# A change to a kernel

A Trainium2 kernel in raw Bass. Each change is traced through the code before it is run; then its result is given, and at the end why.

## The inputs

From the reference program:

~~~python
kernel_name = 'mk_conv_seq_d2_conv_nchw512_8b27bb'
~~~

The reference program's inputs, by name, type and shape:

~~~text
x: float32 [1, 512, 64, 64]
L0_conv_gn_w: float32 [512]
L0_conv_gn_b: float32 [512]
L0_conv_wq: float32 [512, 512]
L0_conv_bq: float32 [512]
L0_conv_wk: float32 [512, 512]
L0_conv_bk: float32 [512]
L0_conv_wv: float32 [512, 512]
L0_conv_bv: float32 [512]
L0_conv_wo: float32 [512, 512]
L0_conv_bo: float32 [512]
L1_conv_w_qkv: float32 [1536, 512]
L1_conv_w_dw: float32 [1536, 1, 5, 5]
L1_conv_w_pw: float32 [192, 8, 8]
L1_conv_w_proj: float32 [512, 1024]
L1_conv_bn_gamma: float32 [512]
L1_conv_bn_beta: float32 [512]
~~~

## The kernel

This version passes the check below. Parts that the changes do not touch are left out, as marked.

~~~python
from contextlib import ExitStack
import concourse.bass as bass
from concourse import mybir
F32 = mybir.dt.float32
F32R = mybir.dt.float32r
ALU = mybir.AluOpType
ACT = mybir.ActivationFunctionType
AX = mybir.AxisListType
P = 128
C = 512
IMG = 64
N = IMG * IMG
KC = C // P
BANK = 512
CHUNKS = N // BANK
# ... lines 16 to 18 left out
HD = C // HEADS
# ... lines 20 to 23 left out
class Scratch:
    def __init__(self, nc):
        self.qh = nc.dram_tensor("scratch_qh", (C, N), F32, kind="Internal").ap()
        self.ql = nc.dram_tensor("scratch_ql", (C, N), F32, kind="Internal").ap()
# ... lines 28 to 34 stand in the diff
def stage_qkv(nc, x, chan, wqT, wkT, wvT, bv, group_mean, scr, v_tok):
    with ExitStack() as ctx:
        def sb(name, shape, dt=F32):
            return ctx.enter_context(nc.sbuf_tensor(name, shape, dt))
        def sem(name):
            return ctx.enter_context(nc.semaphore(name))
        xs = sb("a_x", [P, KC, N])
# ... lines 42 to 58 left out
        ps = [ctx.enter_context(nc.psum_tensor(f"a_ps{i}", [P, BANK], F32)) for i in range(8)]
# ... lines 60 to 75 left out
        stored = [sem(f"a_stored_{r}") for r in "qk"]
        TILES = 12
        block = ctx.enter_context(nc.Block())
        @block.sync
        def _(sp):
# ... lines 81 to 87 left out
            with sp.Fori(0, CHUNKS // 2) as i:
                for b in range(2):
                    n = i * 2 + b
                    for r, (hi_d, lo_d) in enumerate(((scr.qh, scr.ql), (scr.kh, scr.kl))):
                        sp.wait_ge(low_done, done(n * 8 + 4 * r + 4))
                        for dst, src in ((hi_d, high), (lo_d, low)):
                            sp.dma_start(
                                dst.rearrange("(k p) n -> p k n", p=P)[:, :, bass.ds(n * BANK, BANK)],
                                src[:, r, :, :].bitcast(F32)).then_inc(stored[r], 16)
# ... lines 97 to 99 left out
        def _(dve):
# ... lines 101 to 142 left out
            for at in (slice(0, BANK), slice(BANK, N)):
                for k in range(KC):
                    dve.tensor_scalar(xs[:, k, at], xs[:, k, at], aff[:, 0, 0, k:k + 1],
                                      aff[:, 0, 1, k:k + 1], ALU.mult, ALU.add).then_inc(qn_ready, 1)
            with dve.Fori(0, CHUNKS // 2) as i:
                for b in range(2):
                    n = i * 2 + b
                    for m in range(8):
# ... lines 151 to 153 left out
                        if t == 0:
                            dve.wait_ge(stored[r], done(n * 32))
                        bias = par[:, t, 2 + r:3 + r]
# ... lines 157 to 159 left out
                    for t in range(4):
                        g = b * TILES + 8 + t
                        dve.wait_ge(mm_done, done(n * TILES + 8 + t + 1))
# ... lines 163 to 165 left out
        def _(act):
# ... lines 167 to 173 left out
            def normalise(n, b):
                for k in range(KC):
                    last = act.activation(vn[:, b, k, :], xs[:, k, bass.ds(n * BANK, BANK)], ACT.Identity,
                                          bias=aff[:, 1, 1, k:k + 1], scale=aff[:, 1, 0, k:k + 1])
                last.then_inc(vn_ready, 1)
            def pair(i, final):
                for b in range(2):
                    n = i * 2 + b
                    if not (final and b == 1):
                        act.wait_ge(qn_ready, 2 * KC)
                        act.wait_ge(mm_done, done(n * TILES))
                        normalise(n + 1, 1 - b)
                    for m in range(8):
                        r, t = m // 4, m % 4
                        g = b * TILES + m
                        act.wait_ge(mm_done, done(n * TILES + m + 1))
                        if t == 0:
                            act.wait_ge(stored[r], done(n * 32))
                            act.wait_ge(low_done, done(n * 8))
                        act.activation(high[:, r, t, :], ps[g % 8][:], ACT.Identity,
                                       bias=par[:, t, 2 + r:3 + r]).then_inc(high_done, 1)
# ... lines 195 to 235 left out
def stage_attention(nc, x, scr, v_tok, x1, x_in, ident_d):
# ... lines 237 to 259 left out
    with ExitStack() as ctx:
        def sb(name, shape, dt=F32):
            return ctx.enter_context(nc.sbuf_tensor(name, shape, dt))
        def pb(name, shape):
            return ctx.enter_context(nc.psum_tensor(name, shape, F32))
        def sem(name):
            return ctx.enter_context(nc.semaphore(name))
# ... lines 267 to 303 left out
        den_stored = sem("b_den_stored")
# ... lines 305 to 340 left out
        def _(sp):
# ... lines 342 to 344 left out
            def load_k(head, par):
                for row, name in ((0, "kh"), (HD, "kl"), (2 * HD, "kh")):
                    sp.dma_start(kst[row:row + HD, par, :].bitcast(F32), heads[name][head]).then_inc(k_in[par], 16)
# ... lines 348 to 351 left out
            def load_shift(u, b):
                sp.wait_ge(shift_low, done(u + 1))
                for half, row in ((0, mhigh), (1, mlow)):
                    sp.dma_start(qst[SUMS + half:SUMS + half + 1, b, :].bitcast(F32).rearrange(
                        "o (t j) -> o t j", j=P),
                        row[:].bitcast(F32)).then_inc(shift_in, 16)
# ... lines 358 to 378 left out
            def turn(i, first, final):
                for u, head, par, c in units(i):
                    place = par * UNITS + c
                    if not (first and place == 0):
                        store(u - 1, head if c else head - 1, (c - 1) % UNITS)
                    sp.wait_ge(scored, done(u * HS))
                    if not (final and place + 3 >= TURN):
                        load_q(i * HEADS_PER_TURN + (place + 3) // UNITS, (place + 3) % UNITS, (place + 3) % QBUF)
                    if c == 0 and not (first and par == 0) and not (final and par == 1):
                        load_k(head + 1, 1 - par)
                    if final and 2 <= place < 6:
                        load_x(place - 2)
                    if not (final and place == TURN - 1):
                        load_shift(u + 1, (place + 1) % QBUF)
# ... lines 393 to 420 left out
        def _(pe):
# ... lines 422 to 438 left out
            def times_v(u, head, par, c, pair):
# ... lines 440 to 444 left out
                for half in range(2):
                    for odd in range(2):
                        kt = 2 * pair + odd
                        row = (half * 2 + odd) * HD
                        mm = pe.matmul(pout[row:row + HD, :], vst[:, par, kt, :],
# ... lines 450 to 452 left out
            def denominators(u, o):
# ... lines 454 to 456 left out
                for half in range(2):
                    for s in range(2):
                        row = (half * 2 + s) * HD
                        mm = pe.matmul(pden[row:row + 1, :], ones[:],
# ... lines 461 to 472 left out
            def turn(i, first, final):
                for u, head, par, c in units(i):
                    place = par * UNITS + c
                    behind = not (first and place == 0)
                    pe.wait_ge(shift_in, done((u + 1) * 32))
                    for pair in range(PAIRS):
                        ahead, products = max_part(pair)
                        target = place + ahead
                        if final and target >= TURN:
                            products = ()
                        t_par, t_buf = target // UNITS % 2, target % QBUF
                        if pair == PAIRS - EARLY and products:
                            pe.wait_ge(q_in[t_buf], done((i * (TURN // QBUF) + target // QBUF + 1) * 48))
                            if target % UNITS == 0:
                                pe.wait_ge(k_in[t_par], done((i + target // TURN + 1) * 48))
                        for part in range(4):
                            scores(u, 4 * pair + part, par, place % QBUF)
                            for m in products[part:part + 1] if part < 3 else ():
                                max_product(u + ahead, m, t_par, t_buf)
                        if pair % 2:
                            for old in (pair - 3, pair - 2):
                                if old >= 0:
                                    times_v(u, head, par, c, old)
                                elif behind:
                                    times_v(u - 1, head, par if c else 1 - par, (c - 1) % UNITS, PAIRS + old)
                        if pair % (OCT // 2) == OCT // 2 - 1:
                            o = pair // (OCT // 2)
                            if o:
                                denominators(u, o - 1)
                            elif behind:
                                denominators(u - 1, OCTS - 1)
                        for m in products[3:]:
                            max_product(u + ahead, m, t_par, t_buf)
                        if pair == PAIRS - EARLY and not (final and place == TURN - 1):
                            transpose_shift(u + 1)
# ... lines 508 to 515 left out
        def _(act):
            def read_out(u):
                act.wait_ge(times_v_done, done((u + 1) * PAIRS))
                act.wait_ge(out_stored, done(u * 32))
                act.activation(outn[:], pout[:], ACT.Copy).then_inc(out_read, 1)
            def read_den(u):
                act.wait_ge(den_done, done((u + 1) * OCTS))
                act.wait_ge(den_stored, done(u * 32))
                act.activation(outd[:], pden[:], ACT.Copy).then_inc(den_read, 1)
# ... lines 525 to 529 left out
            def copy_v(head, par):
                act.activation(vst[:, par, :, :], v_tok[:, :, bass.ds(head * HD, HD)],
                               ACT.Copy).then_inc(v_in, 1)
# ... lines 533 to 553 left out
            def turn(i, first, final):
                for u, head, par, c in units(i):
                    place = par * UNITS + c
                    unit(u, head, par, c, not (first and place == 0),
                         c == 1 and not (final and par == HEADS_PER_TURN - 1), not (final and place == TURN - 1))
# ... lines 559 to 567 left out
        def _(dve):
# ... lines 569 to 576 left out
            def low_shift(u):
                dve.wait_ge(shift_high, done(u + 1))
                dve.wait_ge(shift_in, done(u * 32))
                dve.scalar_tensor_tensor(mlow[:], pmax[max_bank(T_AT)][0:QT, 0:P], -1.0, mhigh[:].bitcast(F32),
                                         ALU.mult, ALU.subtract).then_inc(shift_low, 1)
# ... lines 582 to 597 left out
            def turn(i, final):
                for u, head, par, c in units(i):
                    place = par * UNITS + c
                    for pair in range(PAIRS):
                        ahead, products = max_part(pair)
                        if final and place + ahead >= TURN:
                            products = ()
                        shift = not (final and place == TURN - 1)
                        if pair == PAIRS - EARLY and shift:
                            top(u + 1, (place + 1) % 2)
                        for n in range(PER_PAIR):
                            if n == PER_PAIR - 1 and pair % (OCT // 2) == OCT // 2 - 1:
                                o = pair // (OCT // 2)
                                add(u * OCTS + o, o % 2)
                            if products:
                                read_max(u + ahead, products[n], (place + ahead) % 2)
                            if n == 0 and pair == PAIRS - EARLY + 1 and shift:
                                low_shift(u + 1)
# ... lines 616 to 618 left out
def stage_output(nc, x1, x_in, chan_o, woT, ident_d, scr):
    R2 = 0.5 ** 0.5
    RING = 3
    WIDE = N // 2
    with ExitStack() as ctx:
        def sb(name, shape, dt=F32):
            return ctx.enter_context(nc.sbuf_tensor(name, shape, dt))
        def pb(name):
            return ctx.enter_context(nc.psum_tensor(name, [P, BANK], F32))
        def sem(name):
            return ctx.enter_context(nc.semaphore(name))
# ... lines 630 to 639 left out
        dens = sb("c_dens", [P, 2, BANK])
# ... lines 641 to 646 left out
        den_in = sem("c_den_in")
        ident_in = sem("c_ident_in")
        w_in = sem("c_w_in")
        att_in = [sem(f"c_att_in{r}") for r in range(RING)]
# ... lines 651 to 666 left out
        def _(sp):
            for s in range(2):
                sp.dma_start(dens[:, s, :], scr.att_den[:, s, :].rearrange("h (a n) -> h a n", n=BANK)).then_inc(den_in, 16)
            sp.dma_start(ident[:], ident_d).then_inc(ident_in, 16)
            for n in range(CHUNKS):
                r, at = n % RING, slice(n * BANK, (n + 1) * BANK)
                if n >= RING:
                    sp.wait_ge(att_low, n - RING + 1)
# ... lines 675 to 681 left out
        def _(pe):
# ... lines 683 to 693 left out
            for n in range(CHUNKS):
                if n + 1 < CHUNKS:
                    lay_out(n + 1)
                for t in range(KC):
# ... lines 698 to 707 left out
                    for k in range(KC):
                        mm = pe.matmul(pout[t][:], w_hi[:, k, t * P:(t + 1) * P], att_lo[:, n % 2, k, :],
                                       start=False, stop=(k == KC - 1))
                    mm.then_inc(mm_done, 1)
        @block.scalar
        def _(act):
            act.wait_ge(ident_in, 16)
            rows = ident[:].rearrange("p (h n) -> p n h", n=CHUNKS)
            for n in range(CHUNKS):
                act.activation(sel[:, n, :, :], rows[:, n, :].unsqueeze(2).to_broadcast([P, HEADS, HD]),
                               ACT.Copy).then_inc(selected, 1)
            act.wait_ge(w_in, 32)
            act.activation(w_hi[:], w[:], ACT.Copy).then_inc(w_high, 1)
# ... lines 721 to 723 left out
            def scale(half):
                for k in range(KC):
                    at = x1[:, k, half * WIDE:(half + 1) * WIDE]
                    act.activation(at, at, ACT.Identity, bias=bor[:, k:k + 1], scale=R2).then_inc(scaled, 1)
            scale(0)
            for n in range(CHUNKS):
# ... lines 730 to 732 left out
                act.activation(att_hi[:, n % 2, :, :], att[:, n % RING, :, :], ACT.Copy).then_inc(att_high, 1)
# ... lines 734 to 736 left out
        def _(dve):
            def quotients(n):
                r = n % RING
                dve.wait_ge(att_in[r], (n // RING + 1) * 32)
                dve.tensor_tensor(att[:, r, :, :], att[:, r, :, :], odd[:, r, :, :], ALU.add).then_inc(joined, 1)
                dve.wait_ge(joined, n + 1)
                for k in range(KC):
                    dve.wait_ge(spread, n * KC + k + 1)
                    dve.tensor_tensor(att[:, r, k, :], att[:, r, k, :], pinv[k][:], ALU.mult).then_inc(divided, 1)
# ... lines 746 to 751 left out
            dve.wait_ge(den_in, 32)
            dve.tensor_tensor(dens[:, 0, :], dens[:, 0, :], dens[:, 1, :], ALU.add).then_inc(chain, 1)
            dve.wait_ge(chain, 1)
            dve.reciprocal(inv[:], dens[:, 0, :]).then_inc(chain, 1)
# ... lines 756 to 763 left out
            for n in range(CHUNKS):
# ... lines 765 to 768 left out
                for t in range(KC):
# ... lines 770 to 773 left out
                    dve.scalar_tensor_tensor(at, pout[t][:], R2, at, ALU.mult, ALU.add).then_inc(added, 1)
GH = 8
ROLES = 3
GROUPS = C // P
# ... lines 778 to 780 left out
HPG = P // GH
EPS_ATT = 1e-15
def stage_linear(nc, w_all, dw_all, pw_all, mask_d, heads_d, ident_d, scr, x1):
    ALONE = 4
    SUPER = CHUNKS - ALONE
    TILES = GROUPS * ROLES
# ... lines 787 to 795 stand in the diff
        return i // CHUNKS % ROLES
    def chunk_of(kind, i):
        return i % CHUNKS if kind == "c" else (i + SUPER) % CHUNKS
    def main_step(kind, i):
        return i if kind == "c" else i + CHUNKS
    STEPS = LAST + CHUNKS + LAG[Q] + 2
    PIECES = [(kind, i) for i in range(LAST) for kind in "xc"]
    posts_at = {s: {kind: [i for k, i in PIECES if k == kind and main_step(k, i) + LAG[role_of(i)] == s]
                    for kind in "xc"} for s in range(STEPS)}
    times_at = {s: [(k, i) for k, i in PIECES if role_of(i) == V and main_step(k, i) + 2 == s]
                for s in range(STEPS)}
    number, before, latest = {}, {}, {}
# ... lines 808 to 824 stand in the diff
        return 0 if kind == "c" else 1
    with ExitStack() as ctx:
        def sb(name, shape, dt=F32):
            return ctx.enter_context(nc.sbuf_tensor(name, shape, dt))
        def pb(name):
            return ctx.enter_context(nc.psum_tensor(name, [P, BANK], F32))
        def sem(name):
            return ctx.enter_context(nc.semaphore(name))
# ... lines 833 to 839 stand in the diff
        dsum = sb("d_dsum", [P, 2, ALONE * BANK])
        piece = {kind: sb(f"d_piece_{kind}", [P, RING, BANK]) for kind in "cx"}
        tk = sb("d_tk", [P, 2 * CHUNKS * SUB, P])
# ... lines 843 to 851 stand in the diff
        ident = sb("d_ident", [P, P])
        pmain, pvk = pb("d_pmain"), pb("d_pvk")
        pdw = [pb(f"d_pdw{i}") for i in range(4)]
        ppost = [pb(f"d_ppost{i}") for i in range(2)]
        consts = sem("d_consts")
        zeroed = sem("d_zeroed")
# ... lines 858 to 862 left out
        burst_done = sem("d_burst_done")
        l_done = sem("d_l_done")
        x_read = sem("d_x_read")
        post_done = sem("d_post_done")
        post_read = sem("d_post_read")
        vk_done = sem("d_vk_done")
        vk_read = sem("d_vk_read")
# ... lines 870 to 875 stand in the diff
            for dst, src in ((mask, mask_d), (hmask, heads_d), (ident, ident_d)):
                sp.dma_start(dst[:], src).then_inc(consts, 16)
            for r in range(4):
                at = slice(r * BLK, (r + 1) * BLK)
                sp.dma_start(maskq[at, :], mask_d[at, at]).then_inc(consts, 16)
            def load(T):
                b = T % 2
                if T >= 2:
                    sp.wait_ge(c_done, (T - 1) * CHUNKS)
                    sp.wait_ge(dlink, (T - 1) * TAPN)
                    sp.wait_ge(built, T - 1)
                sp.dma_start(w[:, b, :, :], w_all[T].rearrange("(k p) o -> p k o", p=P)).then_inc(loaded[b], 16)
                sp.dma_start(dw[:, b, :], dw_all[T]).then_inc(loaded[b], 16)
                sp.dma_start(pw[:, b, :], pw_all[T]).then_inc(loaded[b], 16)
# ... lines 890 to 912 stand in the diff
            def build(T):
# ... lines 914 to 922 stand in the diff
                                   dw[:, b, :].unsqueeze(2).to_broadcast([P, TAPN, BLK]),
                                   ALU.mult).then_inc(built, 1)
            def blocks(g, kind):
                at = part_of(kind)
                pool.wait_ge(vk_read, g * 2 + at + 1)
                if g:
# ... lines 929 to 936 stand in the diff
                blocks(g, "c")
                build(g * ROLES + Q)
                blocks(g, "x")
                if g + 1 < GROUPS:
                    build((g + 1) * ROLES + K)
                    build((g + 1) * ROLES + V)
# ... lines 943 to 949 stand in the diff
                if n == 0:
                    pe.wait_ge(loaded[b], (T // 2 + 1) * 48)
                if i:
                    pe.wait_ge(c_read, i)
                for k in range(KC):
                    mm = pe.matmul(pmain[:], w[:, b, k, :], x1[:, k, n * BANK:(n + 1) * BANK],
                                   start=(k == 0), stop=(k == KC - 1))
                mm.then_inc(c_done, 1)
            def conv5(T):
# ... lines 959 to 961 left out
                if T:
                    pe.wait_ge(x_read, T * CHUNKS)
                for tap in range(TAPN):
                    dy, dx = tap // TAPS, tap % TAPS
                    for r in range(4):
                        rows = slice(r * BLK, (r + 1) * BLK)
                        for c in range(SUPER):
                            y = (ALONE + c) * ROWS + dy
                            mm = pe.matmul(pdw[r][c * BLK:(c + 1) * BLK, :].rearrange("p (r c) -> p r c", c=IMG),
# ... lines 971 to 983 stand in the diff
            def post(kind, i):
                pe.wait_ge(c_read if kind == "c" else x_read, i + 1)
                mine = piece[kind][:, i % RING, :]
                if role_of(i) == Q:
                    at = part_of(kind)
# ... lines 989 to 996 stand in the diff
                    for s in range(SUB):
                        tr = pe.transpose(out[:, s * P:(s + 1) * P], mine[:, s * P:(s + 1) * P], ident[:])
                    tr.then_inc(post_done, 1)
            def times_k(kind, i):
                n, at = chunk_of(kind, i), part_of(kind)
                v = v_number[kind, i]
                pe.wait_ge(post_read, number[kind, i, "tr"] + 1)
                first, end = i % CHUNKS == 0, i % CHUNKS == CHUNKS - 1
                if first and v:
                    pe.wait_ge(vk_read, group_of(i) * 2 + at)
                for s in range(SUB):
                    mm = pe.matmul(pvk[:, 0:P + 1], tk[:, (at * CHUNKS + n) * SUB + s, :], tv[kind][:, i % 2, s, :],
                                   start=(first and s == 0), stop=(end and s == SUB - 1))
                mm.then_inc(vk_done, 1)
            for s in range(STEPS):
                if s < LAST:
                    conv1(s)
                for kind, i in times_at[s]:
                    times_k(kind, i)
# ... lines 1016 to 1030 stand in the diff
                if i >= RING:
                    act.wait_ge(post_done, final[kind, i - RING] + 1)
                return piece[kind][:, i % RING, :]
            def read_conv1(i):
                T, n = i // CHUNKS, i % CHUNKS
                act.wait_ge(c_done, i + 1)
                if n == 0 and T >= 2:
                    act.wait_ge(dlink, (T - 1) * TAPN)
                    act.wait_ge(burst_done, T - 1)
                act.activation(ypad[:, T % 2, 2 + n * ROWS:2 + (n + 1) * ROWS, 2:2 + IMG],
# ... lines 1041 to 1056 stand in the diff
                if role == Q:
# ... lines 1058 to 1067 stand in the diff
                if role == K:
                    if i % CHUNKS == 0 and group:
                        end = ((group - 1) * ROLES + V) * CHUNKS + CHUNKS - 1
                        act.wait_ge(vk_done, v_number[kind, end] + 1)
                    first = (at * CHUNKS + n) * SUB
                    act.activation(tk[:, first:first + SUB, :], src, ACT.Copy).then_inc(post_read, 1)
                else:
                    if (kind, i - 2) in v_number:
                        act.wait_ge(vk_done, v_number[kind, i - 2] + 1)
                    elif group:
                        end = ((group - 1) * ROLES + V) * CHUNKS + CHUNKS - 2 + i % 2
                        act.wait_ge(vk_done, v_number[kind, end] + 1)
                    act.activation(tv[kind][:, i % 2, :, 0:P], src, ACT.Copy).then_inc(post_read, 1)
            def read_vk(kind, i):
                count = group_of(i) * 2 + part_of(kind)
# ... lines 1083 to 1085 left out
                act.activation(vks[:], pvk[:, 0:P + 1], ACT.Copy).then_inc(vk_read, 1)
            for s in range(STEPS):
                x = s - CHUNKS
                if 0 <= x < LAST and x % CHUNKS < SUPER:
                    read_conv5(x)
                if s < LAST:
                    read_conv1(s)
                for kind, i in times_at[s]:
                    if i % CHUNKS == CHUNKS - 1:
                        read_vk(kind, i)
# ... lines 1096 to 1116 stand in the diff
                    src = ypad[:, b, dy:dy + ALONE * ROWS, dx:dx + IMG]
                    if tap == 0:
                        add = dve.tensor_scalar(acc, src, dw[:, b, tap:tap + 1], None, ALU.mult)
                    else:
# ... lines 1121 to 1126 stand in the diff
    HALF = N // 2
    with ExitStack() as ctx:
        def sb(name, shape, dt=F32):
            return ctx.enter_context(nc.sbuf_tensor(name, shape, dt))
        def sem(name):
            return ctx.enter_context(nc.semaphore(name))
        w = sb("f_w", [P, MS, C])
        par = sb("f_par", [P, KC, 2])
# ... lines 1135 to 1141 stand in the diff
        var = sb("f_var", [P, KC])
        sd = sb("f_sd", [P, KC])
# ... lines 1144 to 1152 stand in the diff
        divided = sem("f_divided")
        mm_done = sem("f_mm_done")
        copied = sem("f_copied")
# ... lines 1156 to 1162 left out
        stored = sem("f_stored")
        block = ctx.enter_context(nc.Block())
        @block.sync
# ... lines 1166 to 1200 stand in the diff
                    sp.dma_start(out[t * P:(t + 1) * P, h * HALF:(h + 1) * HALF],
                                 proj[:, t, h * HALF:(h + 1) * HALF]).then_inc(stored, 16)
            sp.wait_ge(stored, KC * 2 * 16)
        @block.tensor
        def _(pe):
            pe.wait_ge(w_in, 32)
            with pe.Fori(0, CHUNKS // 2) as i:
                for b in range(2):
                    n = i * 2 + b
                    for t in range(KC):
# ... lines 1211 to 1213 left out
                        for m in range(MS):
                            mm = pe.matmul(ps[b * KC + t][:], w[:, m, t * P:(t + 1) * P], num[:, b, m, :],
                                           start=(m == 0), stop=(m == MS - 1))
                        mm.then_inc(mm_done, 1)
        @block.scalar
        def _(act):
            with act.Fori(0, CHUNKS // 2) as i:
                for b in range(2):
                    n = i * 2 + b
                    for t in range(KC):
                        act.wait_ge(mm_done, done(n * KC + t + 1))
                        act.activation(proj[:, t, bass.ds(n * BANK, BANK)], ps[b * KC + t][:],
                                       ACT.Copy).then_inc(copied, 1)
# ... lines 1227 to 1229 left out
            for t in range(KC):
                for h in range(2):
                    at = proj[:, t, h * HALF:(h + 1) * HALF]
                    act.activation(at, at, ACT.Identity, bias=coef[:, 1, t:t + 1],
                                   scale=coef[:, 0, t:t + 1]).then_inc(scaled, 1)
        @block.vector
        def _(dve):
            links = 0
            def link(ins):
                nonlocal links
# ... lines 1240 to 1250 stand in the diff
                        dve.wait_ge(num_in[b], done(16 * (n // 2 + 1)))
                    dve.wait_ge(rden_in[part], done(64 * (n + 1)))
                    at = num[:, b, part * GROUPS:(part + 1) * GROUPS, :]
                    dve.tensor_tensor(at, at, rden[:, part, :, :], ALU.mult).then_inc(divided, 1)
            def measure(n):
# ... lines 1256 to 1267 stand in the diff
            dve.wait_ge(w_in, 32)
            dve.wait_ge(measured, done(KC * CHUNKS))
            for t in range(KC):
# ... lines 1271 to 1274 left out
            link(dve.reciprocal(rstd[:], sd[:]))
            link(dve.tensor_tensor(tmp[:], rstd[:], rstd[:], ALU.mult))
            link(dve.tensor_tensor(tmp[:], tmp[:], var[:], ALU.mult))
            link(dve.tensor_scalar(tmp[:], tmp[:], -0.5, 1.5, ALU.mult, ALU.add))
            link(dve.tensor_tensor(rstd[:], rstd[:], tmp[:], ALU.mult))
            link(dve.tensor_tensor(coef[:, 0, :], rstd[:], par[:, :, 0], ALU.mult))
            link(dve.tensor_tensor(tmp[:], mv[:, :, 0], coef[:, 0, :], ALU.mult))
            dve.tensor_tensor(coef[:, 1, :], par[:, :, 1], tmp[:], ALU.subtract).then_inc(coef_ready, 1)
            for t in range(KC):
                for h in range(2):
                    dve.wait_ge(scaled, t * 2 + h + 1)
                    at = slice(h * HALF, (h + 1) * HALF)
                    dve.tensor_tensor(proj[:, t, at], proj[:, t, at], x1[:, t, at], ALU.add).then_inc(summed, 1)
def conv_seq(nc, x, chan, wqT, wkT, wvT, bv, bo, woT, w_all, dw_all, pw_all, wprojT, chan_bn,
             group_mean, mask, hmask, ident, out):
    scr = Scratch(nc)
    with nc.sbuf_tensor("v_tok", [P, N // P, C], F32) as v_tok, nc.semaphore("x_in") as x_in:
# ... lines 1292 to 1297 left out
def kernel(**inputs):
# ... lines 1299 to 1309 left out
    pw = l1["w_pw"].reshape(GROUPS, HPG, ROLES, GH, GH)[:, :, roles].transpose(0, 2, 1, 4, 3)
# ... lines 1311 to 1338 left out
~~~

## The check

Each version is built for the chip and then run in the instruction-level simulator with its race detector on. The run must end, and the outputs must be finite and agree with the reference within bounds. A version can fail by a data race, a semaphore race, a deadlock, NaN or inf, wrong values, a read of memory that it has not written, or a refusal by the build. The simulator fills memory that was never written with NaN and refuses most reads of bytes that still belong to an earlier tile.

## Change 1, to the kernel above

~~~diff
--- before.py
+++ after.py
@@ -28,7 +28,6 @@
         self.kh = nc.dram_tensor("scratch_kh", (C, N), F32, kind="Internal").ap()
         self.kl = nc.dram_tensor("scratch_kl", (C, N), F32, kind="Internal").ap()
         self.num = nc.dram_tensor("scratch_num", (2, GROUPS, P, N), F32, kind="Internal").ap()
-        self.den = nc.dram_tensor("scratch_den", (2, GROUPS, HPG, N), F32, kind="Internal").ap()
         self.rden = nc.dram_tensor("scratch_rden", (2 * GROUPS * HPG, N), F32, kind="Internal").ap()
         self.att = nc.dram_tensor("scratch_att", (2, HEADS, HD, N), F32, kind="Internal").ap()
         self.att_den = nc.dram_tensor("scratch_att_den", (HEADS, 2, N), F32, kind="Internal").ap()
@@ -787,9 +786,10 @@
     TAPN = TAPS * TAPS
     SUB = BANK // P
     K, V, Q = range(ROLES)
-    LAG = {K: 1, V: 1, Q: 3}
-    RING = 4
+    LAG = {K: 1, V: 1, Q: 2}
+    RING = 6
     OUT_RING = 4
+    QUAD = 4
     BLK = P // 4
     LAST = TILES * CHUNKS
     def role_of(i):
@@ -808,17 +808,31 @@
     for s in range(STEPS):
         for kind in "xc":
             for i in posts_at[s][kind]:
-                parts = (("num", 0), ("den", 1)) if role_of(i) == Q else (("tr", 1 if kind == "x" else 0),)
+                if role_of(i) != Q:
+                    parts = (("tr", 1 if kind == "x" else 0),)
+                elif i % QUAD == QUAD - 1:
+                    parts = (("num", 0), ("den", 1))
+                else:
+                    parts = (("num", 0),)
                 for what, bank in parts:
                     n = len(number)
                     number[kind, i, what] = n
                     before[n] = latest.get(bank)
                     latest[bank] = n
-    final = {(kind, i): number[kind, i, "den" if role_of(i) == Q else "tr"] for kind, i in PIECES}
+    final = {(kind, i): number[kind, i // QUAD * QUAD + QUAD - 1, "den"] if role_of(i) == Q
+             else number[kind, i, "tr"] for kind, i in PIECES}
     v_order = [p for s in range(STEPS) for p in times_at[s]]
     v_number = {p: n for n, p in enumerate(v_order)}
-    q_order = sorted((p for p in PIECES if role_of(p[1]) == Q), key=lambda p: number[(*p, "den")])
+    q_order = sorted((p for p in PIECES if role_of(p[1]) == Q), key=lambda p: number[(*p, "num")])
     q_number = {p: n for n, p in enumerate(q_order)}
+    quads = [p for p in q_order if p[1] % QUAD == QUAD - 1]
+    quad_number = {p: n for n, p in enumerate(quads)}
+    def inverted_before(kind, i):
+        return min(main_step(kind, i) // CHUNKS + 1, TILES)
+    quads_before = {T: [p for p in quads if inverted_before(*p) == T] for T in range(TILES + 1)}
+    quads_after = {T * CHUNKS + ALONE + 3: quads_before[T] for T in range(TILES)}
+    quads_after[TILES * CHUNKS + ALONE] = [p for p in quads_before[TILES] if p[0] == "c"]
+    quads_after[STEPS] = [p for p in quads_before[TILES] if p[0] == "x"]
     def group_of(i):
         return i // CHUNKS // ROLES
     def part_of(kind):
@@ -833,7 +847,6 @@
         w = sb("d_w", [P, 2, KC, P])
         dw = sb("d_dw", [P, 2, TAPN])
         pw = sb("d_pw", [P, 2, P])
-        bd = sb("d_bd", [P, 2, P])
         bdq = sb("d_bdq", [P, 2, BLK])
         wtap = sb("d_wtap", [P, 2, TAPN, BLK])
         ypad = sb("d_ypad", [P, 2, PAD, PAD])
@@ -843,9 +856,9 @@
         tv = {kind: sb(f"d_tv_{kind}", [P, 2, SUB, P + 1]) for kind in "cx"}
         vks = sb("d_vks", [P, P + 1])
         num_w = sb("d_num_w", [P, 2, P])
-        den_w = sb("d_den_w", [P, 2, HPG])
+        den_w = sb("d_den_w", [P, 2, BLK])
         num = sb("d_num", [P, OUT_RING, BANK])
-        den = sb("d_den", [HPG, OUT_RING, BANK])
+        den = sb("d_den", [P, 2, BANK])
         mask = sb("d_mask", [P, P])
         maskq = sb("d_maskq", [P, BLK])
         hmask = sb("d_hmask", [P, HPG])
@@ -870,6 +883,8 @@
         vk_used = sem("d_vk_used")
         dlink = sem("d_dlink")
         stored = [sem(f"d_stored{i}") for i in range(OUT_RING)]
+        den_stored = [sem(f"d_den_stored{i}") for i in range(2)]
+        inverted = sem("d_inverted")
         block = ctx.enter_context(nc.Block())
         @block.sync
         def _(sp):
@@ -890,23 +905,35 @@
             def store(kind, i):
                 q, n, at = q_number[kind, i], chunk_of(kind, i), part_of(kind)
                 r = q % OUT_RING
-                sp.wait_ge(post_read, number[kind, i, "den"] + 1)
+                sp.wait_ge(post_read, number[kind, i, "num"] + 1)
                 sp.dma_start(scr.num[at, group_of(i), :, n * BANK:(n + 1) * BANK],
                              num[:, r, :]).then_inc(stored[r], 16)
-                sp.dma_start(scr.den[at, group_of(i), :, n * BANK:(n + 1) * BANK],
-                             den[:, r, :]).then_inc(stored[r], 16)
+            def store_quad(kind, i):
+                q, at = quad_number[kind, i], part_of(kind)
+                row = (at * GROUPS + group_of(i)) * HPG
+                sp.wait_ge(inverted, q + 1)
+                for c in range(QUAD):
+                    n = chunk_of(kind, i - QUAD + 1 + c)
+                    sp.dma_start(scr.rden[row:row + HPG, n * BANK:(n + 1) * BANK],
+                                 den[c * BLK:c * BLK + HPG, q % 2, :]).then_inc(den_stored[q % 2], 16)
             load(0)
             load(1)
             for s in range(STEPS):
                 T, k = s // CHUNKS, s % CHUNKS
                 if k == 5 and 2 <= T + 1 < TILES:
                     load(T + 1)
+                for p in quads_after.get(s, ()):
+                    store_quad(*p)
                 for kind in "xc":
                     for i in posts_at[s][kind]:
                         if role_of(i) == Q:
                             store(kind, i)
+            for p in quads_after[STEPS]:
+                store_quad(*p)
             for r in range(OUT_RING):
-                sp.wait_ge(stored[r], len(range(r, len(q_order), OUT_RING)) * 32)
+                sp.wait_ge(stored[r], len(range(r, len(q_order), OUT_RING)) * 16)
+            for r in range(2):
+                sp.wait_ge(den_stored[r], len(range(r, len(quads), 2)) * 16 * QUAD)
         @block.gpsimd
         def _(pool):
             pool.wait_ge(consts, 16 * 7)
@@ -914,9 +941,8 @@
                 b = T % 2
                 pool.wait_ge(loaded[b], (T // 2 + 1) * 48)
                 if T >= 2:
-                    pool.wait_ge(l_done, (T - 1) * ALONE)
+                    pool.wait_ge(l_done, T - 1)
                     pool.wait_ge(burst_done, T - 1)
-                pool.tensor_tensor(bd[:, b, :], pw[:, b, :], mask[:], ALU.mult)
                 pool.tensor_tensor(bdq[:, b, :], pw[:, b, 0:BLK], maskq[:], ALU.mult).then_inc(bd_made, 1)
                 pool.wait_ge(bd_made, T + 1)
                 pool.tensor_tensor(wtap[:, b, :, :], bdq[:, b, :].unsqueeze(1).to_broadcast([P, TAPN, BLK]),
@@ -929,8 +955,9 @@
                     i = ((g - 1) * ROLES + Q) * CHUNKS + CHUNKS - 1
                     pool.wait_ge(post_done, number[kind, i, "den"] + 1)
                 pool.tensor_tensor(num_w[:, at, :], vks[:, 0:P], mask[:], ALU.mult)
-                pool.tensor_scalar(den_w[:, at, :], hmask[:], vks[:, P:P + 1], None,
+                pool.tensor_scalar(den_w[:, at, 0:HPG], hmask[:], vks[:, P:P + 1], None,
                                    ALU.mult).then_inc(vk_used, 1)
+            pool.wait_ge(zeroed, 7)
             build(0)
             build(1)
             for g in range(GROUPS):
@@ -943,7 +970,7 @@
         @block.tensor
         def _(pe):
             pe.wait_ge(consts, 16 * 7)
-            pe.wait_ge(zeroed, 6)
+            pe.wait_ge(zeroed, 7)
             def conv1(i):
                 T, n = i // CHUNKS, i % CHUNKS
                 b = T % 2
@@ -971,13 +998,16 @@
                                            wtap[rows, b, tap, :], ypad[rows, b, y:y + ROWS, dx:dx + IMG],
                                            start=(tap == 0), stop=(tap == TAPN - 1))
                 mm.then_inc(burst_done, 1)
-            def mix(i):
-                T, n = i // CHUNKS, chunk_of("x", i)
-                if n == 0:
-                    pe.wait_ge(dlink, (T + 1) * TAPN)
-                    pe.wait_ge(x_read, T * CHUNKS + SUPER)
-                pe.matmul(pdw[n][:], bd[:, T % 2, :], dsum[:, T % 2, n * BANK:(n + 1) * BANK],
-                          start=True, stop=True).then_inc(l_done, 1)
+            def mix(T):
+                b = T % 2
+                pe.wait_ge(dlink, (T + 1) * TAPN)
+                pe.wait_ge(x_read, T * CHUNKS + SUPER)
+                for r in range(4):
+                    rows = slice(r * BLK, (r + 1) * BLK)
+                    for c in range(ALONE):
+                        mm = pe.matmul(pdw[r][c * BLK:(c + 1) * BLK, :], bdq[rows, b, :],
+                                       dsum[rows, b, c * BANK:(c + 1) * BANK], start=True, stop=True)
+                mm.then_inc(l_done, 1)
             def free(n):
                 if before[n] is not None:
                     pe.wait_ge(post_read, before[n] + 1)
@@ -989,8 +1019,12 @@
                     pe.wait_ge(vk_used, group_of(i) * 2 + at + 1)
                     free(number[kind, i, "num"])
                     pe.matmul(ppost[0][:], num_w[:, at, :], mine, start=True, stop=True).then_inc(post_done, 1)
-                    free(number[kind, i, "den"])
-                    pe.matmul(ppost[1][0:HPG, :], den_w[:, at, :], mine, start=True, stop=True).then_inc(post_done, 1)
+                    if i % QUAD == QUAD - 1:
+                        free(number[kind, i, "den"])
+                        for c in range(QUAD):
+                            mm = pe.matmul(ppost[1][c * BLK:(c + 1) * BLK, :], den_w[:, at, :],
+                                           piece[kind][:, (i - QUAD + 1 + c) % RING, :], start=True, stop=True)
+                        mm.then_inc(post_done, 1)
                 else:
                     free(number[kind, i, "tr"])
                     out = ppost[1 if kind == "x" else 0]
@@ -1016,15 +1050,15 @@
                 for i in posts_at[s]["x"]:
                     post("x", i)
                 x = s - CHUNKS
-                if 0 <= x < LAST and x % CHUNKS >= SUPER:
-                    mix(x)
+                if 0 <= x < LAST and x % CHUNKS == SUPER:
+                    mix(x // CHUNKS)
                 for i in posts_at[s]["c"]:
                     post("c", i)
                 if s < LAST and s % CHUNKS == CHUNKS - 1:
                     conv5(s // CHUNKS)
         @block.scalar
         def _(act):
-            act.wait_ge(zeroed, 6)
+            act.wait_ge(zeroed, 7)
             def func(i):
                 return ACT.Copy if role_of(i) == V else ACT.Relu
             def slot(kind, i):
@@ -1041,16 +1075,15 @@
                                pmain[:].rearrange("p (r c) -> p r c", c=IMG), ACT.Copy)
                 act.activation(slot("c", i), pmain[:], func(i)).then_inc(c_read, 1)
             def read_conv5(i):
-                c = i % CHUNKS
-                act.wait_ge(burst_done, i // CHUNKS + 1)
+                c = i % SUPER
+                if i % CHUNKS < SUPER:
+                    act.wait_ge(burst_done, i // CHUNKS + 1)
+                else:
+                    act.wait_ge(l_done, i // CHUNKS + 1)
                 out = slot("x", i)
                 for r in range(4):
                     last = act.activation(out[r * BLK:(r + 1) * BLK, :], pdw[r][c * BLK:(c + 1) * BLK, :], func(i))
                 last.then_inc(x_read, 1)
-            def read_mix(i):
-                T, n = i // CHUNKS, chunk_of("x", i)
-                act.wait_ge(l_done, T * ALONE + n + 1)
-                act.activation(slot("x", i), pdw[n][:], func(i)).then_inc(x_read, 1)
             def read_post(kind, i):
                 n, at, group = chunk_of(kind, i), part_of(kind), group_of(i)
                 role = role_of(i)
@@ -1058,10 +1091,14 @@
                     r = q_number[kind, i] % OUT_RING
                     act.wait_ge(post_done, number[kind, i, "num"] + 1)
                     if q_number[kind, i] >= OUT_RING:
-                        act.wait_ge(stored[r], q_number[kind, i] // OUT_RING * 32)
+                        act.wait_ge(stored[r], q_number[kind, i] // OUT_RING * 16)
                     act.activation(num[:, r, :], ppost[0][:], ACT.Copy).then_inc(post_read, 1)
-                    act.wait_ge(post_done, number[kind, i, "den"] + 1)
-                    act.activation(den[:, r, :], ppost[1][0:HPG, :], ACT.Copy, bias=EPS_ATT).then_inc(post_read, 1)
+                    if i % QUAD == QUAD - 1:
+                        act.wait_ge(post_done, number[kind, i, "den"] + 1)
+                        d = quad_number[kind, i]
+                        if d >= 2:
+                            act.wait_ge(den_stored[d % 2], d // 2 * 16 * QUAD)
+                        act.activation(den[:, d % 2, :], ppost[1][:], ACT.Copy, bias=EPS_ATT).then_inc(post_read, 1)
                     return
                 act.wait_ge(post_done, number[kind, i, "tr"] + 1)
                 src = ppost[1 if kind == "x" else 0][:].rearrange("p (s c) -> p s c", c=P)
@@ -1096,21 +1133,28 @@
                 for i in posts_at[s]["x"]:
                     read_post("x", i)
                 if 0 <= x < LAST and x % CHUNKS >= SUPER:
-                    read_mix(x)
+                    read_conv5(x)
                 for i in posts_at[s]["c"]:
                     read_post("c", i)
         @block.vector
         def _(dve):
+            dve.memset(den_w[:], 0.0).then_inc(zeroed, 1)
             for b in range(2):
                 dve.memset(ypad[:, b, :, :], 0.0).then_inc(zeroed, 1)
                 for kind in "cx":
                     dve.memset(tv[kind][:, b, :, P:P + 1], 1.0).then_inc(zeroed, 1)
+            def invert(kind, i):
+                dve.wait_ge(post_read, number[kind, i, "den"] + 1)
+                at = den[:, quad_number[kind, i] % 2, :]
+                dve.reciprocal(at, at).then_inc(inverted, 1)
             for T in range(TILES):
                 b = T % 2
+                for p in quads_before[T]:
+                    invert(*p)
                 dve.wait_ge(loaded[b], (T // 2 + 1) * 48)
                 dve.wait_ge(c_read, T * CHUNKS + ALONE + 1)
                 if T >= 2:
-                    dve.wait_ge(l_done, (T - 1) * ALONE)
+                    dve.wait_ge(l_done, T - 1)
                 acc = dsum[:, b, :].rearrange("p (r c) -> p r c", c=IMG)
                 for tap in range(TAPN):
                     dy, dx = tap // TAPS, tap % TAPS
@@ -1121,6 +1165,8 @@
                         dve.wait_ge(dlink, T * TAPN + tap)
                         add = dve.scalar_tensor_tensor(acc, src, dw[:, b, tap:tap + 1], acc, ALU.mult, ALU.add)
                     add.then_inc(dlink, 1)
+            for p in quads_before[TILES]:
+                invert(*p)
 def stage_project(nc, wprojT, chan_bn, scr, x1, out):
     BN_EPS = 1e-5
     MS = 2 * GROUPS
@@ -1135,7 +1181,6 @@
         num = sb("f_num", [P, 2, MS, BANK])
         rden = sb("f_rden", [P, 2, GROUPS, BANK])
         proj = sb("f_proj", [P, KC, N])
-        dens = proj[:, 0:2, :]
         stats = sb("f_stats", [P, KC, CHUNKS, 6])
         mv = sb("f_mv", [P, KC, 2])
         coef = sb("f_coef", [P, 2, KC])
@@ -1144,9 +1189,6 @@
         rstd = sb("f_rstd", [P, KC])
         tmp = sb("f_tmp", [P, KC])
         ps = [ctx.enter_context(nc.psum_tensor(f"f_ps{i}", [P, BANK], F32)) for i in range(8)]
-        den_in = [sem(f"f_den_in{i}") for i in range(2)]
-        inverted = sem("f_inverted")
-        inv_out = [sem(f"f_inv_out{i}") for i in range(2)]
         w_in = sem("f_w_in")
         num_in = [sem(f"f_num_in{i}") for i in range(2)]
         rden_in = [sem(f"f_rden_in{i}") for i in range(2)]
@@ -1166,35 +1208,23 @@
         def _(sp):
             for s in (*num_in, *rden_in, divided, mm_done, copied, measured):
                 sp.sem_inc(s, CREDIT)
-            def store_inverse(n, b):
-                at = bass.ds(n * BANK, BANK)
-                sp.wait_ge(inverted, n + 1)
-                sp.dma_start(scr.rden[:, at], dens[:, 1, at]).then_inc(inv_out[b], 16)
-            for s, at in zip(den_in, (slice(0, BANK), slice(BANK, N))):
-                sp.dma_start(dens[:, 0, at], scr.den.rearrange("a g h n -> (a g h) n")[:, at]).then_inc(s, 16)
             sp.dma_start(w[:], wprojT.rearrange("(m p) o -> p m o", p=P)).then_inc(w_in, 16)
             sp.dma_start(par[:], chan_bn).then_inc(w_in, 16)
-            def turn(i, final):
+            def turn(i):
                 for b in range(2):
                     n = i * 2 + b
                     at = bass.ds(n * BANK, BANK)
                     sp.wait_ge(mm_done, done(n * KC - KC))
                     sp.dma_start(num[:, b, :, :], scr.num.rearrange("a g p n -> p (a g) n")[
                         :, :, at]).then_inc(num_in[b], 16)
-                    sp.wait_ge(inv_out[b], 16 * (i + 1))
                     for part in range(2):
                         sp.wait_ge(divided, done(n * 2 + part - 1))
                         for g in range(GROUPS):
                             row = (part * GROUPS + g) * HPG
                             sp.dma_start(rden[:, part, g, :], scr.rden[row:row + HPG, at].unsqueeze(1)
                                          .to_broadcast([HPG, GH, BANK])).then_inc(rden_in[part], 16)
-                    if not final:
-                        store_inverse(n + 2, b)
-            store_inverse(0, 0)
-            store_inverse(1, 1)
-            with sp.Fori(0, CHUNKS // 2 - 1) as i:
-                turn(i, False)
-            turn(CHUNKS // 2 - 1, True)
+            with sp.Fori(0, CHUNKS // 2) as i:
+                turn(i)
             for t in range(KC):
                 for h in range(2):
                     sp.wait_ge(summed, t * 2 + h + 1)
@@ -1240,11 +1270,6 @@
                 links += 1
                 ins.then_inc(link_s, 1)
                 dve.wait_ge(link_s, links)
-            def invert(n):
-                at = slice(n * BANK, (n + 1) * BANK)
-                if n < 2:
-                    dve.wait_ge(den_in[n], 16)
-                dve.reciprocal(dens[:, 1, at], dens[:, 0, at]).then_inc(inverted, 1)
             def divide(n, b):
                 for part in range(2):
                     if part == 0:
@@ -1256,12 +1281,8 @@
                 for t in range(KC):
                     dve.wait_ge(copied, done(n * KC + t + 1))
                     dve.bn_stats(stats[:, t, n, :], proj[:, t, n * BANK:(n + 1) * BANK]).then_inc(measured, 1)
-            invert(0)
-            invert(1)
             divide(0, 0)
             for n in range(CHUNKS):
-                if n + 2 < CHUNKS:
-                    invert(n + 2)
                 if n + 1 < CHUNKS:
                     divide(n + 1, (n + 1) % 2)
                 measure(n)
~~~

### Trace

1. Hunks, in order.
 - `Scratch`: DRAM `scr.den` removed.
 - Constants: `LAG[Q]` 3 to 2, `RING` 4 to 6, `QUAD = 4` added.
 - Numbering: a "den" post exists only for i % 4 == 3; `final`, `q_order`, `quads`, `quad_number`, `quads_before` and `quads_after` are new or changed.
 - Buffers: `bd` gone; `den_w` becomes [P, 2, 32]; `den` becomes [P, 2, BANK].
 - Semaphores: `den_stored[2]` and `inverted` added.
 - SP: `store` writes only num; `store_quad` writes `scr.rden`.
 - Pool: `l_done` counts per tile, `den_w` is written on 0:HPG, `zeroed` is 7.
 - PE: `mix(T)` uses `bdq` in 16 small matmuls; the den post is four matmuls into `ppost[1]`.
 - ACT: `read_conv5` serves both halves; the den read waits on `den_stored`.
 - DVE: memset of `den_w`, and `invert`.
 - `stage_project`: the inversion, its semaphores and its `dens` view are removed, and the SP loop has one form.

2. Numbers. CHUNKS = 4096/512 = 8, ALONE = SUPER = 4, TILES = 12, LAST = 96. K, V, Q = 0, 1, 2, so the first Q tile is T = 2, with i = 16..23. Kind "c" has main step i and kind "x" has i + 8. With `LAG[Q]` = 2, c posts at i + 2 (steps 18..25) and x posts at i + 10 (steps 26..33).

3. Is `den_w` zeroed before its first use? The DVE memset adds one to `zeroed` and the six older memsets make 7. Pool, PE and ACT each wait for 7. Pool then writes columns 0:16, so columns 16:32 stay 0. Those rows of `ppost[1]` are 0, plus EPS_ATT 1e-15, and the reciprocal is 1e15, which is finite and never stored, because `store_quad` takes `c * BLK:c * BLK + HPG`.

4. Are the mix matmuls legal and correct? `mix(T)` has lhsT `bdq[rows, b, :]` (32×32) and rhs `dsum[rows, b, ...]` (32×512), with output `pdw[r][c*32:(c+1)*32]`. Each row tile r has its own bank, as in `conv5`. The Trainium skill's PSUM page says two row tiles may not share a bank at once; here they do not. The reader takes `c = i % SUPER`; for i % 8 = 4..7 that is c = 0..3, which equals `chunk_of("x", i)`. The wait `x_read, T * CHUNKS + SUPER` covers the four conv5 reads of those banks. `l_done` now rises once per tile: `l_done, i // CHUNKS + 1` on ACT and `T - 1` on Pool and DVE agree.

5. Does the piece ring hold a whole quad? The den post of i = 19 reads pieces 16..19. Slot reuse for piece i waits on `final[kind, i - RING]`; for i = 22 that is the den of quad 16..19, posted at i = 19. For c this is PE step 21, while ACT writes piece 22 at step 22. For i = 24, `final` of 18 is the same den. For i = 26, i − 6 = 20 gives the den of 23, posted at step 25, before step 26. ACT's earlier steps supply what that post needs. This closes.

6. Order of `post_done` and `post_read` numbering. PE posts x then c in each step, and ACT reads in the same order; for Q both take num, then den when i % 4 == 3. The numbering loop uses the same rule, so counts agree.

7. Quad numbers. The first group has quads ending at c19 (step 21), c23 (step 25), x19 (step 29) and x23 (step 33). `quads` follows the num numbers, so d = 0, 1, 2, 3. `inverted_before` gives min(19 // 8 + 1, 12) = 3 for c19, likewise 3 for c23, and 4 for x19 and x23 (27 // 8 + 1 and 31 // 8 + 1).
 DVE inverts d = 0 and 1 ahead of tile 3's taps, waiting for `post_read` of c19 and c23, which ACT reaches at steps 21 and 25. `inverted` therefore reaches 2 without trouble.

8. When does SP store d = 0? `quads_after = {T * CHUNKS + ALONE + 3: quads_before[T] ...}` puts `quads_before[3]` at key 3·8 + 4 + 3 = 31. SP calls `store_quad(*p)` at the head of step 31, after all the stores of steps up to 30.

9. When does ACT first need that store? Reading x19's den has d = 2: `if d >= 2: act.wait_ge(den_stored[d % 2], d // 2 * 16 * QUAD)`, which is `den_stored[0]` ≥ 64. This is in ACT's step 29. Only `store_quad` increments `den_stored`, 4 × 16 for d = 0, at SP's step 31.

10. Can SP get to step 31 while ACT stands in step 29? SP at step 29 runs `store("x", 19)`, waiting on `number["x", 19, "num"] + 1`. ACT increments for that num before its den wait, so this passes. SP at step 30 has `posts_at[30]["x"]` = [20] and runs `store("x", 20)`: `sp.wait_ge(post_read, number[kind, i, "num"] + 1)`. The num of x20 is numbered after the den of x19, and `post_read` rises only by ACT in that order. ACT performs it at step 30, after the den of x19. SP therefore cannot pass step 30, and ACT cannot pass step 29.

11. Could something else break the cycle? SP is one in-order stream with blocking waits, and so is ACT. No credit for `den_stored` is added in the printed code: the diff creates it beside `inverted`, and the SP body starts at once with the constant loads. DVE does not increment it. With the old lag of 3, x19's den would be read at step 30 and SP's next item would be step 31's quad store; with lag 2 one more num store stands between. The cycle depends on fixed program order alone, so it holds on every schedule.

12. Remaining places. `stage_project` drops `inv_out`; the `rden` rows (at·4 + g)·16 match between `store_quad` and the load's `row`. SP's final waits cover stored num and rden: 16 per num store, 64 per quad. Space: two piece rings grow by 8192 bytes per partition, `den` shrinks by 4096, `bd` by 1024, and `den_w` grows by 128; the total cannot be formed from the printed lines. No earlier fault shows before step 29.

13. Weighing. The certain fault is ACT at step 29 waiting for `den_stored[0]` ≥ 64 while SP at step 30 waits for ACT's num read of x20. PE and DVE then starve behind ACT. The forecast is a deadlock in the first Q group's x half, before any output is written.

Verdict before the run: it deadlocks (chance of passing: 4 in 100).

### Result

The version deadlocked.

~~~text
DeadlockException: Deadlock detected!
simulate(): machine quiescent with 12 timeline(s) still parked — deadlock:
  Core 0: SP waits for ACT, ACT waits for SP.
  The program has branches, so an instruction said to be still to come may never run.
  Core 0: SP is stuck at I-22960 (DMACopy, kernel.py:909): d_post_read (Sem179) is 50 and must be >= 53. ACT I-30637 (Activation, kernel.py:1101) would add 1, but ACT is stuck at it; 157 more instructions would add to it.
  Core 0: ACT is stuck at I-30637 (Activation, kernel.py:1101): d_den_stored0 (Sem188) is 0 and must be >= 64. SP I-22962 (DMACopy, kernel.py:917) would add 16, but comes 1 instruction after I-22960, where SP is stuck; 31 more instructions would add to it.
  Core 0: DVE is stuck at I-32038 (Reciprocal, kernel.py:1149): d_post_read (Sem179) is 50 and must be >= 51. ACT I-30637 (Activation, kernel.py:1101) would add 1, but ACT is stuck at it; 157 more instructions would add to it.
  Core 0: PE is stuck at I-25084 (Matmult, kernel.py:1021): d_post_read (Sem179) is 50 and must be >= 52. ACT I-30637 (Activation, kernel.py:1101) would add 1, but ACT is stuck at it; 157 more instructions would add to it.
  Core
~~~

## Trying a fix

Steps 9 and 10 found this: ACT awaits `d_den_stored0` at 64 for x19's denominator, while SP awaits `d_post_read` at 53 for x20, with 50 reached. The quad store needs a place before x20's store; key offset `ALONE + 2` supplies step 30's head.

~~~diff
--- before.py
+++ after.py
@@ -831,5 +831,5 @@
         return min(main_step(kind, i) // CHUNKS + 1, TILES)
     quads_before = {T: [p for p in quads if inverted_before(*p) == T] for T in range(TILES + 1)}
-    quads_after = {T * CHUNKS + ALONE + 3: quads_before[T] for T in range(TILES)}
+    quads_after = {T * CHUNKS + ALONE + 2: quads_before[T] for T in range(TILES)}
     quads_after[TILES * CHUNKS + ALONE] = [p for p in quads_before[TILES] if p[0] == "c"]
     quads_after[STEPS] = [p for p in quads_before[TILES] if p[0] == "x"]
~~~

SP passes x19's numerator store, then stores quads 0 and 1 before it waits for x20. Their inversions need only ACT's steps 21 and 25 and DVE's tile 2, so ACT's step 29 is released. Keys 54 and 78 do the same for the next groups; the last group's key 100 already precedes step 101. No count or space changes. The remaining risk is a fault later in the run or in the left-out lines. Chance of passing: 91 in 100.

The patched version passed the check.

The run confirms that key offset `ALONE + 2` removes the cycle in the first three groups, that the last group's key needed no move, and that no second fault shows in the simulator; the patched version was not run on a chip. It cures the fault. Step 30's numerator store now stands behind eight quad copies and their wait on `inverted`. A third slot in `den`, with its own semaphore, would by the same trace also remove the cycle, for 2048 bytes more per partition; it was not run, and the printed lines do not show whether that space is free.

## Why change 1 failed

The rule comes from the code: each stream blocks in program order, so a wait must not depend on an increment that stands, in another stream, behind a wait for the first stream's own later increments. Before the change, `store` wrote num and den together and freed a slot four Q pieces ahead of its reuse. A chip would hang too: the Trainium skill's hang page lists unsatisfiable semaphore waits as a cause.

The trace in hindsight. The forecast of a deadlock was right. Steps 8 to 10 decided it and hold, and the passing run of the patched version, which moves only the store's key, bears them out. Step 12 left the space total open because lines are left out; the version was built and reached the simulator, so space was no obstacle. Step 11 relied on printed code alone for the absence of other increments of `den_stored`. The message agrees: it names one SP copy and counts 31 more, which makes the 32 copies of the eight even quads in `store_quad`.

To carry over. When a change adds a buffer freed by a store on another in-order queue, moves that store or shortens a lag, find the consumer step that first needs the freed slot and check that the store's place in its queue comes before any wait that this consumer must satisfy later.
